# A change to a kernel

A Trainium2 kernel in raw Bass for eight cores. Each change is traced through the code before it is run; then its result is given, and at the end why.

## The inputs

From the reference program:

~~~python
kernel_name = 'mk_recurrent_d1_jaxref_2048_f9881f'
def setup_inputs(seed: int = 0):
    np.random.seed(seed)
    _w = jnp.asarray
    def _L0_attn_setup():
        import jax, jax.numpy as jnp
        import numpy as np
        H = 16
        KVH = 4
        D = 128
        HID = 2048
        EPS = 1e-06
        GROUPS = H // KVH
        def elu_plus_one(x):
            return jax.nn.elu(x) + 1.0
        def _repeat_kv(x, b, s):
            x = x.reshape(b, s, KVH, 1, D)
            x = jnp.broadcast_to(x, (b, s, KVH, GROUPS, D))
            return x.reshape(b, s, H * D)
        def _split_heads(x, b, s, nh):
            return x.reshape(b, s, nh, D).transpose(0, 2, 1, 3)
        key = jax.random.key(seed)
        ks = jax.random.split(key, 8)
        s = 0.02
        return {'hidden_states': jax.random.normal(ks[0], (2, 4096, HID), jnp.float32), 'Wq': jax.random.normal(ks[1], (H * D, HID), jnp.float32) * s, 'bq': jnp.zeros((H * D,), jnp.float32), 'Wk': jax.random.normal(ks[2], (KVH * D, HID), jnp.float32) * s, 'bk': jnp.zeros((KVH * D,), jnp.float32), 'Wv': jax.random.normal(ks[3], (KVH * D, HID), jnp.float32) * s, 'bv': jnp.zeros((KVH * D,), jnp.float32), 'Wo': jax.random.normal(ks[4], (HID, H * D), jnp.float32) * s}
    _L0_attn_in = _L0_attn_setup()
    def _L0_ffn_setup():
        import jax, jax.numpy as jnp
        import numpy as np
        @jax.custom_vjp
        def ste_sign(x):
            return jnp.sign(x)
        def _ste_fwd(x):
            return (jnp.sign(x), None)
        def _ste_bwd(_, g):
            return (g,)
        ste_sign.defvjp(_ste_fwd, _ste_bwd)
        D_MODEL = 2048
        D_HIDDEN = 8192
        key = jax.random.key(seed)
        k_x, k_up, k_dn = jax.random.split(key, 3)
        x = jax.random.normal(k_x, (2, 2048, D_MODEL), dtype=jnp.float32)
        up_weight = jax.random.normal(k_up, (D_HIDDEN, D_MODEL), dtype=jnp.float32) * 0.02
        down_weight = jax.random.normal(k_dn, (D_MODEL, D_HIDDEN), dtype=jnp.float32) * 0.02
        up_scale = jnp.ones((D_HIDDEN,), dtype=jnp.float32)
        down_scale = jnp.ones((D_MODEL,), dtype=jnp.float32)
        output_scale = jnp.ones((1,), dtype=jnp.float32)
        return {'x': x, 'up_weight': up_weight, 'down_weight': down_weight, 'up_scale': up_scale, 'down_scale': down_scale, 'output_scale': output_scale}
    _L0_ffn_in = _L0_ffn_setup()
    _d = {
        "L0_attn_hidden_states": _L0_attn_in["hidden_states"],
        "L0_attn_Wq": _L0_attn_in["Wq"],
        "L0_attn_bq": _L0_attn_in["bq"],
        "L0_attn_Wk": _L0_attn_in["Wk"],
        "L0_attn_bk": _L0_attn_in["bk"],
        "L0_attn_Wv": _L0_attn_in["Wv"],
        "L0_attn_bv": _L0_attn_in["bv"],
        "L0_attn_Wo": _L0_attn_in["Wo"],
        "L0_ffn_up_weight": _L0_ffn_in["up_weight"],
        "L0_ffn_down_weight": _L0_ffn_in["down_weight"],
        "L0_ffn_up_scale": _L0_ffn_in["up_scale"],
        "L0_ffn_down_scale": _L0_ffn_in["down_scale"],
        "L0_ffn_output_scale": _L0_ffn_in["output_scale"],
    }
    _x0 = _d["L0_attn_hidden_states"]
    _d["L0_attn_hidden_states"] = jax.random.normal(jax.random.fold_in(jax.random.key(seed), 1), (4, 4096, 2048), dtype=_x0.dtype)
    del _x0
    return _d
~~~

## The kernel

This version passes the check below. Parts that the changes do not touch are left out, as marked.

~~~python
import numpy as np
from contextlib import ExitStack
import concourse.bass as bass
import concourse.mybir as mybir
from concourse.bass_utils import run_bass_kernel_spmd
F32 = mybir.dt.float32
BF16 = mybir.dt.bfloat16
FP8 = mybir.dt.float8e4
AF = mybir.ActivationFunctionType
ALU = mybir.AluOpType
B, S, DM, H, KVH, DH = 4, 4096, 2048, 16, 4, 8192
KD = KVH * 128
# ... lines 13 to 15 left out
T = S // 2
NSUB = S // 128
NOWN = T // 128
NG = DM // 512
KB = 1024
NQ = H // 2
# ... lines 22 to 28 stand in the diff
W1 = dict(p1="a11", p2="a12", p3="s4", p4="a22", p5="s1", p6="s2", p7="s3")
X1 = dict(p1="b11", p2="b21", p3="b22", p4="t4", p5="t1", p6="t2", p7="t3")
# ... lines 31 to 43 stand in the diff
def build():
    nc = bass.Bass("TRN2", target_bir_lowering=False)
# ... lines 46 to 50 left out
    wo_pre = ext("wo_pre", [4, 128, 8 * 1024])
    up_pre = ext("up_pre", [HC, 128, DM])
    dn_pre = ext("dn_pre", [NJ, 128, 4 * 1024])
# ... lines 54 to 62 left out
    aS = ext("aS", [14, 128, 8 * 512], "Internal", BF16)
    hS = ext("hS", [4, 14, 128, 8 * 512], "Internal", BF16)
    wS = ext("wS", [4, 7, 128, 8 * 1024], "Internal", FP8)
    sS = ext("sS", [T // 128, NG, 128, 512], "Internal", BF16)
    with ExitStack() as top:
        def sem(name):
            return top.enter_context(nc.semaphore(name))
# ... lines 70 to 88 left out
        r0 = sb("r0", [128, 7 * 16 * KB // 2], BF16)
        r1 = sb("r1", [128, 92 * KB // 2], BF16)
        def part(slab, kb0, nbytes, dt):
            b0 = int(kb0 * KB)
            piece = slab[:, b0 // 2:(b0 + nbytes) // 2]
            return piece if dt == BF16 else piece.bitcast(dt)
# ... lines 95 to 105 left out
        bk_bc = part(r1, 88, 2 * KB, F32)
        bv_bc = part(r1, 90, 2 * KB, F32)
        BUNPOS = dict(a11=0, a12=1, a21=2, s1=2, a22=3, s2=4, s3=5, s4=6)
        def bun(g, name):
# ... lines 110 to 120 stand in the diff
        hst_blocks = part(r1, 59, 4 * KB, BF16)
        hst_sums = part(r1, 63, 8 * KB, BF16)
        a11 = [part(r1, 71, 2 * KB, BF16), part(r1, 89, 2 * KB, BF16)]
        c_s1 = part(r1, 73, 4 * KB, F32)
# ... lines 125 to 129 left out
        rec = [part(r1, 38 + 2 * i, 2 * KB, F32) for i in range(2)]
        e_q = part(r1, 85, 4 * KB, F32)
        hr = [part(r1, k, 8 * KB, BF16) for k in (28, 0, 42, 14)]
        acc1 = ([part(r0, 96 + 2 * i, 2 * KB, F32) for i in range(8)] +
# ... lines 134 to 140 stand in the diff
        s_ld = [part(r0, 56 + i, KB, BF16) for i in range(4)]
        t_g = ([part(r0, 80 + 2 * i, 2 * KB, F32) for i in range(4)] +
               [part(r1, 81 + 2 * i, 2 * KB, F32) for i in range(4)])
        x_ld = [part(r0, 88 + 2 * i, 2 * KB, F32) for i in range(4)]
        with ExitStack() as pa:
            ps_tr = [pa.enter_context(nc.psum_tensor(f"ps_tr{i}", [128, DM], BF16))
                     for i in range(2)]
            ps_k = pa.enter_context(nc.psum_tensor("ps_k", [128, 512], F32))
            ps_v = pa.enter_context(nc.psum_tensor("ps_v", [128, 512], F32))
            ps_kv = pa.enter_context(nc.psum_tensor("ps_kv", [128, KD], F32))
            ps_ks = pa.enter_context(nc.psum_tensor("ps_ks", [128, KVH], F32))
        PA = top.enter_context(nc.psum_tensor("psA", [128, 1024], F32))
        PB = top.enter_context(nc.psum_tensor("psB", [128, 1024], F32))
# ... lines 154 to 156 left out
        CHAIN = dict(p1=PA, p2=PA, p6=PB, p7=PB, p4=PB, p5=PC, p3=PC)
        BK = [PA[:, 0:512], PA[:, 512:1024], PB[:, 0:512], PB[:, 512:1024],
# ... lines 159 to 171 left out
        xn_s = sem("xn_s")
# ... lines 173 to 188 left out
        p_s = {p: sem(f"{p}_s") for p in PROD1}
# ... lines 190 to 204 left out
        rel_s = sem("rel_s")
        hsum_s = sem("hsum_s")
# ... lines 207 to 216 stand in the diff
        hused_s = sem("hused_s")
        wd_in = [sem(f"wd_in{i}") for i in range(8)]
        wused_s = sem("wused_s")
        mm2_s = sem("mm2_s")
# ... lines 221 to 227 stand in the diff
        t1_s = sem("t1_s")
        tmul_s = sem("tmul_s")
# ... lines 230 to 232 left out
        y_out = [sem(f"y_out{i}") for i in range(8)]
        def xn_dst(st):
            if st < NOWN:
                half = r0[:, (st // 8) * 16384:(st // 8 + 1) * 16384]
# ... lines 237 to 241 left out
            tile = [a11[g % 2], hst("a22"), hst("a12"), hst("a21")][r // 2]
            return tile[:, (r % 2) * 512:(r % 2 + 1) * 512]
# ... lines 244 to 258 stand in the diff
                if st == 0:
                    e.wait_ge(ident_s, 2)
                if st >= 2:
                    e.wait_ge(fm_s, st - 1)
                for dc in range(DC):
                    mm = e.transpose(ps_tr[st % 2][:, dc * 128:(dc + 1) * 128],
                                     xn_tm[st % 3][:, dc * 128:(dc + 1) * 128], ident[:])
                mm.then_inc(tr_s, 1)
            def kv_sum(st):
# ... lines 268 to 272 left out
                for kh in range(KVH):
                    first = st == 0 and kh == 0
                    final = st == NSUB - 1 and kh == KVH - 1
                    cols = slice(kh * 128, (kh + 1) * 128)
# ... lines 277 to 386 left out
            def bank_free(stage, pi, tq, b):
                k = group(stage, pi, tq)
                if k == 0:
                    if b == 0:
                        e.wait_ge(rel_s, 4 * (NU - 1) + 1)
                        e.wait_ge(attn_s, 8 * NQ)
                    elif b == 2:
                        e.wait_ge(c21_s, NPAIR)
                    elif b == 4:
                        e.wait_ge(c12_s, NPAIR)
# ... lines 397 to 413 stand in the diff
                            e.wait_ge(wo_in[WOPOS[p]], 64)
                        else:
                            e.wait_ge(wot_s, dict(p5=4, p6=8, p7=12, p4=16)[p])
                    return wo_b[WOPOS[p]]
                i = pi * 4 + kt
                if tq == 0:
                    e.wait_ge(wd_in[i % 8], 16 * (i // 8 + 1))
                return wd[i % 8]
            def bank_product(b, h, w, first, final):
                tt, piece = b // 2, b % 2
                for c in range(8):
                    mm = e.matmul(
                        BK[b],
                        hr[h % 4][:, c * 512 + tt * 128:c * 512 + (tt + 1) * 128],
                        w[:, c * 1024 + piece * 512:c * 1024 + (piece + 1) * 512],
                        start=(first and c == 0), stop=(final and c == 7))
                return mm
            for stage in range(2):
                n_kt = KT[stage]
                for k in range(14):
# ... lines 434 to 447 stand in the diff
                        e.wait_ge(h_in[h % 4], 16 * (h // 4 + 1))
                        w = second_operand(stage, pi, tq, kt)
                        for b in range(8):
                            if kt == 0:
                                bank_free(stage, pi, tq, b)
                            mm = bank_product(b, h, w, kt == 0, kt == n_kt - 1)
                            if kt == n_kt - 1:
                                mm.then_inc(mm2_s, 1)
                            elif b == 7:
                                mm.then_inc(hused_s, 1)
        def vector_program(e):
# ... lines 459 to 482 left out
            def x_sum(k):
                quarter, which = k // 4, k % 4
                cols = slice(quarter * 2048, (quarter + 1) * 2048)
                def q(name):
                    return x_block(name)[:, cols]
                if k == 0:
                    e.wait_ge(vps_s, NOWN)
# ... lines 490 to 495 stand in the diff
                    op = e.tensor_tensor(q("t1"), q("b12"), q("b11"), ALU.subtract)
                elif which == 2:
                    op = e.tensor_tensor(q("t2"), q("b22"), q("t1"), ALU.subtract)
                else:
                    op = e.tensor_tensor(q("t4"), q("b21"), q("t2"), ALU.subtract)
# ... lines 501 to 609 left out
            def attn_mult(g, r):
                n = 8 * g + r
                e.wait_ge(rec_s, n + 1)
                e.wait_ge(pm_s, n + 1)
                if r == 0 and g >= 2:
                    e.wait_ge(a11_out[g % 2], 16 * (g // 2))
                if r == 2 and g >= 1:
                    e.wait_ge(blk_out, 16 * g)
                    e.wait_ge(hsum_s, 4 * g)
                e.tensor_tensor(attn_dst(n), PM[:, :], rec[n % 2], ALU.mult).then_inc(attn_s, 1)
            w_sums(0)
            for g in range(NPAIR):
# ... lines 622 to 640 left out
                if old is not None:
                    attn_mult(old, 4)
# ... lines 643 to 652 stand in the diff
                    h_sums_first(old)
                if NQ < g < NPAIR - 1:
# ... lines 655 to 669 left out
            def wo_sum(k):
                which, cols = k // 4, slice(k % 4 * 2048, (k % 4 + 1) * 2048)
                b11, b21, b12, b22, t2, t1 = [w[:, cols] for w in wo_b]
                if which == 0:
                    if k == 0:
                        e.wait_ge(wo_in[0], 64)
                        e.wait_ge(wo_in[2], 64)
                    op = e.tensor_tensor(t1, b12, b11, ALU.subtract)
                elif which == 1:
                    if k == 4:
                        e.wait_ge(wo_in[3], 64)
                    e.wait_ge(wot_s, k - 3)
                    op = e.tensor_tensor(t2, b22, t1, ALU.subtract)
                elif which == 2:
                    op = e.tensor_tensor(b12, b22, b12, ALU.subtract)
                else:
                    if k == 12:
                        e.wait_ge(mm2_s, 8 * group(0, 2, 0))
                    e.wait_ge(wot_s, k - 7)
                    op = e.tensor_tensor(b21, b21, t2, ALU.subtract)
                op.then_inc(wot_s, 1)
            def finish(n):
                k, t = n % 4, t_g[n % 8]
# ... lines 693 to 768 stand in the diff
                e.wait_ge(aggr, st + 1)
                if st >= 4:
# ... lines 771 to 773 left out
                e.activation(rstd[sl][:], lnv[sl][:], AF.Exp, scale=-0.5).then_inc(rstd_s, 1)
            def ln_apply(st):
                e.wait_ge(negmr_s, st + 1)
                if st >= 3:
# ... lines 778 to 783 stand in the diff
            e.dma_start(bk_bc, bk_d[0:1, :].broadcast_to([128, KD])).then_inc(smalls_in, 16)
            e.dma_start(bv_bc, bv_d[0:1, :].broadcast_to([128, KD])).then_inc(smalls_in, 16)
# ... lines 786 to 790 left out
            for st in range(NSUB):
                if st + 3 < NSUB:
                    ln_rstd(st + 3)
                e.wait_ge(kneg_s, st + 1)
# ... lines 795 to 800 stand in the diff
                    e.wait_ge(sk_s, NSUB)
                elif g <= NQ:
                    e.wait_ge(sq_s, 4 * (g - 1) + 3)
                else:
                    e.wait_ge(rel_s, 4 * (g - 1 - NQ) + 3)
                e.copy(c_s1, PA[:, :]).then_inc(s1_s, 1)
            def copy_c11(g):
                e.wait_ge(p_s["p2"], g + 1)
# ... lines 809 to 822 left out
            def recip(g, r):
# ... lines 824 to 829 left out
                e.activation(rec[n % 2], rec[n % 2], AF.Exp, scale=-1.0).then_inc(rec_s, 1)
            def sign_w(g, half):
                if half == 0:
# ... lines 833 to 846 stand in the diff
                    e.wait_ge(p_s["p2"], g + 1)
                    e.wait_ge(a11_out[g % 2], 16 * (g // 2))
                    e.wait_ge(hsum_s, 4 * (g - 1))
                    op = e.activation(a11[g % 2], PA[:, :], AF.Relu, scale=usc[:, f:f + 1])
                else:
# ... lines 852 to 855 left out
                    op = e.activation(hst(["a11", "a22", "a12", "a21"][k]), CQ[k], AF.Relu,
                                      scale=usc[:, f:f + 1])
                op.then_inc(rel_s, 1)
            for g in range(NPAIR):
                old = g - 1 if 1 <= g <= NQ else None
# ... lines 861 to 871 left out
                if old is not None:
                    recip(old, 7)
                if NQ <= g + 1 < NPAIR:
                    sign_w(g + 1, 0)
                if g >= NQ:
# ... lines 877 to 884 stand in the diff
                    exp_q(g, 1)
                    recip(g, 2)
                    exp_q(g, 2)
                else:
                    relu(g, 1)
# ... lines 890 to 896 stand in the diff
                    y_out[n % 8], 16)
            for stage in range(2):
                for tq in range(2):
                    for b in range(8):
                        pos = tq * 8 + b
                        e.wait_ge(mm2_s, 8 * group(stage, 0, tq) + b + 1)
                        if stage == 0:
                            if pos == 8:
                                e.wait_ge(blk_out, 16 * NPAIR)
# ... lines 906 to 912 stand in the diff
                        e.wait_ge(tmul_s, n + 1)
                        e.activation(t_g[n % 8], t_g[n % 8], AF.Silu,
                                     scale=os_bc[:]).then_inc(silu_s, 1)
# ... lines 916 to 919 left out
        def gpsimd_program(e):
            for i in range(4):
                cols = slice(i * 4 * KD, (i + 1) * 4 * KD)
# ... lines 923 to 928 left out
            for i in range(4):
                cols = slice(i * 4 * KD, (i + 1) * 4 * KD)
                e.dma_start(wvb[:, cols], wv_cm[:, cols]).then_inc(wv_in[i], 16)
            def load_w(g):
# ... lines 933 to 940 left out
                else:
                    e.wait_ge(p_s["p3"], g - 1 if g <= NQ + 1 else g - 2)
                for half in range(2):
                    if g < NQ:
                        src = wq_pre[g + half * NQ, :, :]
                    else:
# ... lines 947 to 976 stand in the diff
                if g == NQ:
                    load_w(NQ + 1)
                elif g > NQ and g + 2 < NPAIR:
# ... lines 980 to 1012 stand in the diff
                e.dma_start(s_ld[k], sS[tok, nn, :, :]).then_inc(s_in[k], 16)
                e.dma_start(x_ld[k], x_own[tok * 128:(tok + 1) * 128, cols]).then_inc(xr_in[k], 16)
            def residual(n):
                k, t = n % 4, t_g[n % 8]
                e.wait_ge(gs_s, n + 1)
                e.wait_ge(xr_in[k], 16 * (n // 4 + 1))
                e.tensor_tensor(t, t, x_ld[k], ALU.add).then_inc(yadd_s, 1)
# ... lines 1020 to 1025 left out
        def sync_program(e):
            def x_load(st):
                sl = st % 3
                src = x_own if st < NOWN else x_oth
                rows = (st % NOWN) * 128
                if st >= 3:
# ... lines 1032 to 1037 stand in the diff
            e.wait_ge(wk_in[3], 16)
            x_load(2)
            e.wait_ge(wv_in[1], 16)
            for st in range(NSUB):
                if st == 1:
# ... lines 1043 to 1048 stand in the diff
                else:
                    i = g - NQ
                    dst = hS[i // 8, b0:b0 + nb, :, i % 8 * 512:(i % 8 + 1) * 512]
                return dst.rearrange("b p n -> p b n")
            def a11_store(g):
                if g < NQ:
                    e.wait_ge(attn_s, 8 * g + 2)
                else:
                    e.wait_ge(rel_s, 4 * (g - NQ) + 1)
                e.dma_start(act_view(g, 12, 2), a11[g % 2].rearrange(
                    "p (b n) -> p b n", b=2)).then_inc(a11_out[g % 2], 16)
            def blocks_store(g):
                if g < NQ:
                    e.wait_ge(attn_s, 8 * g + 6)
                else:
                    e.wait_ge(rel_s, 4 * (g - NQ) + 3)
                e.dma_start(act_view(g, 0, 4), hst_blocks.rearrange(
                    "p (b n) -> p b n", b=4)).then_inc(blk_out, 16)
            def sums_store(g):
# ... lines 1068 to 1078 stand in the diff
                    e.wait_ge(sum_out, 16 * NQ)
                    e.wait_ge(a11_out[0], 16 * (NQ // 2))
                    e.wait_ge(a11_out[1], 16 * (NQ // 2))
                    e.wait_ge(p_s["p3"], NPAIR - 2)
                elif h == 1:
                    e.wait_ge(p_s["p3"], NPAIR - 1)
                elif h == 2:
                    e.wait_ge(jsg_s, 2 * NJ)
                elif h == 3:
                    e.wait_ge(p_s["p3"], NPAIR)
                elif h >= 4:
                    k = h - 4
                    if k < NHO:
                        e.wait_ge(mm2_s, 8 * (k + 1))
                    else:
                        k -= NHO
                        full = k // 4
                        if k % 4 == 3:
                            e.wait_ge(mm2_s, 8 * (NHO + full + 1))
                        else:
                            e.wait_ge(hused_s, 3 * full + k % 4 + 1)
                if h == NHO:
                    e.wait_ge(blk_out, 16 * NPAIR)
                    e.wait_ge(sum_out, 16 * NPAIR)
                    e.wait_ge(a11_out[0], 16 * (NPAIR // 2))
# ... lines 1104 to 1151 stand in the diff
                k = h - NHO
                pi, tq, kt = k // 8, k // 4 % 2, k % 4
                if tq == 0 and pi + 1 < 7:
# ... lines 1155 to 1157 left out
            for k in range(8):
                e.wait_ge(y_out[k], 16 * (NE // 8))
# ... lines 1160 to 1172 left out
    wo_b = Wo.T.reshape(2, 8, 128, 2, 1024).transpose(0, 3, 2, 1, 4).reshape(2, 2, 128, 8 * 1024)
# ... lines 1174 to 1177 left out
        wo_pre=np.ascontiguousarray(
            np.stack([wo_b[0, 0], wo_b[1, 0], wo_b[0, 1], wo_b[1, 1]])),
        up_pre=np.ascontiguousarray(
            up.reshape(HC, 128, DC, 128).transpose(0, 3, 2, 1).reshape(HC, 128, DM)),
        dn_pre=np.ascontiguousarray(np.concatenate(
            [dn_b[0, :, :, 0], dn_b[1, :, :, 0], dn_b[1, :, :, 1], dn_b[0, :, :, 1]], axis=2)),
# ... lines 1184 to 1216 left out
~~~

## The check

Each version is built for the chip and then run in the instruction-level simulator with its race detector on. The run must end, and the outputs must be finite and agree with the reference within bounds. A version can fail by a data race, a semaphore race, a deadlock, NaN or inf, wrong values, a read of memory that it has not written, or a refusal by the build. The simulator fills memory that was never written with NaN and refuses most reads of bytes that still belong to an earlier tile.

## Change 1, to the kernel above

~~~diff
--- before.py
+++ after.py
@@ -22,7 +22,8 @@
 NU = HC // 2
 NPAIR = NQ + NU
 NJ = NU
-J0 = 6
+NKV = 6
+J0 = 9
 SLOT = [g % 2 if g < NQ else (g - NQ) % 3 for g in range(NPAIR)]
 LOADS = [sum(1 for k in range(g + 1) if SLOT[k] == SLOT[g]) for g in range(NPAIR)]
 PROD1 = ["p1", "p6", "p2", "p7", "p5", "p4", "p3"]
@@ -31,13 +32,18 @@
 RPOS = dict(b11=0, b21=1, b12=2, t1=2, b22=3, t2=4, t3=5, t4=6)
 NSLOT = {8: 0, 9: 1, 12: 2, 13: 3, 1: 4, 2: 5, 4: 6, 5: 7}
 MSLOT = {10: 0, 11: 1, 0: 2, 1: 3, 3: 4, 4: 5, 6: 6, 7: 7}
-PROD2 = ["p1", "p2", "p6", "p7", "p5", "p4", "p3"]
+PROD2 = [["p1", "p2", "p3", "p6", "p5", "p7", "p4"],
+         ["p1", "p2", "p6", "p7", "p5", "p4", "p3"]]
 HBLK = dict(p2=0, p4=1, p5=2, p6=3, p7=4, p3=5, p1=6)
 WBLK = dict(p1=0, p2=1, p3=2, p7=3, p5=4, p6=5, p4=6)
 WOPOS = dict(p1=0, p2=1, p3=3, p6=4, p7=2, p5=5, p4=1)
-EMIT = dict(p2=0, p5=1, p4=2, p3=3)
-SUMS = dict(p6=0, p7=1, p5=2)
+EMIT = [dict(p2=0, p5=1, p7=2, p4=3), dict(p2=0, p5=1, p4=2, p3=3)]
+LOWER = [("p7", "p4"), ("p5", "p4")]
+RIGHT = [("p5", "p7"), ("p5", "p3")]
+SUMS = [dict(p3=0, p6=1, p5=2, p7=3), dict(p6=0, p7=1, p5=2)]
 KT = [1, 4]
+LAST = [(b, kt) for b in range(2) for kt in range(3)] + [(0, 3), (1, 3)] + [
+    (b, kt) for b in range(2, 8) for kt in range(4)]
 NHO = 14
 NHD = 56
 NE = 64
@@ -110,11 +116,15 @@
             return part(r1, 14 * SLOT[g] + 2 * BUNPOS[name], 2 * KB, BF16)
         def bun_tile(g, half):
             return part(r1, 14 * SLOT[g] + 4 * half, 4 * KB, BF16)
-        jraw = part(r1, 42, 8 * KB, BF16)
         JFPOS = dict(b11=0, b21=1, b22=2, b12=3, t3=3, t1=4, t2=5, t4=6)
-        jf_all = part(r1, 50, 7 * KB, FP8)
-        def jf(name):
-            return part(r1, 50 + JFPOS[name], KB, FP8)
+        def job_raw(k, half):
+            slab, kb0 = (r0, 64 + 8 * (k % 2)) if k < NKV else (r1, 42)
+            return part(slab, kb0 + 4 * half, 4 * KB, BF16)
+        def job_sign(k, kb0, n):
+            slab, base = (r0, 96 + 8 * (k % 2)) if k < NKV else (r1, 50)
+            return part(slab, base + kb0, n * KB, FP8)
+        def jf(k, name):
+            return job_sign(k, JFPOS[name], 1)
         HPOS = dict(a21=0, a12=1, a22=2, s1=3, s2=4, s3=5, s4=6)
         def hst(name):
             return part(r1, 57 + 2 * HPOS[name], 2 * KB, BF16)
@@ -134,7 +144,7 @@
                 [part(r1, 57 + 2 * i, 2 * KB, F32) for i in range(8)])
         acc3 = [part(r1, k, 2 * KB, F32)
                 for k in (8, 10, 12, 22, 24, 26, 36, 38, 40, 50, 52, 54, 73, 75, 77, 79)]
-        s_st = [part(r1, 85 + i, KB, BF16) for i in range(4)]
+        s_st = [part(r1, 81 + i, KB, BF16) for i in range(8)]
         wo_b = [part(r0, 16 * i, 16 * KB, BF16) for i in range(6)]
         wd = [part(r0, k, 8 * KB, FP8) for k in (0, 8, 16, 24, 32, 40, 64, 72)]
         dsb = part(r0, 48, 8 * KB, F32)
@@ -207,10 +217,10 @@
         a11_out = [sem(f"a11_out{i}") for i in range(2)]
         blk_out = sem("blk_out")
         sum_out = sem("sum_out")
-        j_in = sem("j_in")
+        j_in = [sem(f"j_in{i}") for i in range(2)]
         jsg_s = sem("jsg_s")
         jt_s = sem("jt_s")
-        j_out = sem("j_out")
+        j_out = [sem(f"j_out{i}") for i in range(2)]
         wo_in = [sem(f"wo_in{i}") for i in range(4)]
         wot_s = sem("wot_s")
         h_in = [sem(f"h_in{i}") for i in range(4)]
@@ -221,7 +231,7 @@
         eva_s = sem("eva_s")
         evd_s = sem("evd_s")
         se_s = sem("se_s")
-        s_out = [sem(f"s_out{i}") for i in range(4)]
+        s_out = [sem(f"s_out{i}") for i in range(8)]
         dsb_in = sem("dsb_in")
         s_in = [sem(f"s_in{i}") for i in range(4)]
         xr_in = [sem(f"xr_in{i}") for i in range(4)]
@@ -244,15 +254,18 @@
         def attn_head(n):
             g, r = n // 8, n % 8
             return g + NQ if r // 2 in (1, 2) else g
+        def job_of(g):
+            return g - J0 + NKV if J0 <= g < J0 + NJ - NKV else None
         def group(stage, pi, tq):
             return stage * 14 + pi * 2 + tq
         def sums_before(stage, p, tq):
-            return ((stage * 3 + SUMS[p]) * 2 + tq) * 8
-        def emission(p, pos):
+            return ((stage * len(SUMS[0]) + SUMS[stage][p]) * 2 + tq) * 8
+        def emission(stage, n):
+            p = [q for q in EMIT[stage] if EMIT[stage][q] == n // 16][0]
+            pos = n % 16
             tq, tt, piece = pos // 8, pos % 8 // 2, pos % 2
-            tok = tq * 4 + tt + (8 if p in ("p5", "p4") else 0)
-            n = piece + (2 if p in ("p5", "p3") else 0)
-            return tok, n
+            tok = tq * 4 + tt + (8 if p in LOWER[stage] else 0)
+            return tok, piece + (2 if p in RIGHT[stage] else 0)
         def tensor_program(e):
             def transposes(st):
                 e.wait_ge(xn_s, st + 1)
@@ -397,17 +410,17 @@
                     return
                 before = k - 1
                 bs, bp, bt = before // 14, before % 14 // 2, before % 2
-                name = PROD2[bp]
+                name = PROD2[bs][bp]
                 if name == "p1":
                     e.wait_ge(eva_s, (bs * 2 + bt) * 8 + b + 1)
-                elif name in SUMS:
+                elif name in SUMS[bs]:
                     e.wait_ge(evd_s, sums_before(bs, name, bt) + b + 1)
                 elif bs == 0:
-                    e.wait_ge(se_s, EMIT[name] * 16 + bt * 8 + b + 1)
-                else:
-                    e.wait_ge(t1_s, EMIT[name] * 16 + bt * 8 + b + 1)
+                    e.wait_ge(se_s, EMIT[0][name] * 16 + bt * 8 + b + 1)
+                else:
+                    e.wait_ge(t1_s, EMIT[1][name] * 16 + bt * 8 + b + 1)
             def second_operand(stage, pi, tq, kt):
-                p = PROD2[pi]
+                p = PROD2[stage][pi]
                 if stage == 0:
                     if tq == 0:
                         if p in ("p1", "p2", "p3"):
@@ -434,14 +447,15 @@
                     pi, tq = k // 2, k % 2
                     h0 = k * n_kt + stage * NHO
                     if stage == 1 and k == 13:
-                        for b in range(8):
-                            bank_free(stage, pi, tq, b)
-                            for kt in range(n_kt):
-                                if b == 0:
-                                    e.wait_ge(h_in[(h0 + kt) % 4], 16 * ((h0 + kt) // 4 + 1))
-                                w = second_operand(stage, pi, tq, kt)
-                                mm = bank_product(b, h0 + kt, w, kt == 0, kt == n_kt - 1)
-                            mm.then_inc(mm2_s, 1)
+                        for b, kt in LAST:
+                            if kt == 0:
+                                bank_free(stage, pi, tq, b)
+                            if b == 0:
+                                e.wait_ge(h_in[(h0 + kt) % 4], 16 * ((h0 + kt) // 4 + 1))
+                            w = second_operand(stage, pi, tq, kt)
+                            mm = bank_product(b, h0 + kt, w, kt == 0, kt == n_kt - 1)
+                            if kt == n_kt - 1:
+                                mm.then_inc(mm2_s, 1)
                         continue
                     for kt in range(n_kt):
                         h = h0 + kt
@@ -490,6 +504,11 @@
                     e.wait_ge(fm_s, NOWN)
                 else:
                     e.wait_ge(xs_s, k)
+                if k == 2:
+                    e.wait_ge(jsg_s, 2 * NKV)
+                elif k == 3:
+                    for i in range(2):
+                        e.wait_ge(j_out[i], 16 * (NKV // 2))
                 if which == 0:
                     op = e.tensor_tensor(q("t3"), q("b22"), q("b12"), ALU.subtract)
                 elif which == 1:
@@ -643,10 +662,10 @@
                     attn_mult(old, 5)
                 if g < NQ - 1:
                     w_sums(g + 1)
+                if old is not None:
+                    attn_mult(old, 6)
                 if g < NQ:
                     sq(g, 0)
-                if old is not None:
-                    attn_mult(old, 6)
                 u3(g)
                 if old is not None:
                     attn_mult(old, 7)
@@ -693,76 +712,97 @@
                 e.wait_ge(silu_s, n + 1)
                 e.wait_ge(s_in[k], 16 * (n // 4 + 1))
                 e.tensor_tensor(t, t, s_ld[k], ALU.mult).then_inc(gs_s, 1)
-            def emit(stage, p, pos, bank, acc):
-                n = EMIT[p] * 16 + pos
-                k = n % 4
-                if stage == 0:
-                    if n >= 4:
-                        e.wait_ge(s_out[k], 16 * (n // 4))
-                    e.tensor_tensor(s_st[k], bank, acc, ALU.add).then_inc(se_s, 1)
-                else:
-                    if n == 0:
-                        for i in range(4):
-                            e.wait_ge(s_out[i], 16 * (NE // 4))
-                    if n >= 8:
-                        e.wait_ge(y_out[n % 8], 16 * (n // 8))
-                    e.tensor_tensor(t_g[n % 8], bank, acc, ALU.add).then_inc(t1_s, 1)
+            def emit_s(p, pos, bank, acc):
+                n = EMIT[0][p] * 16 + pos
+                k = n % 8
+                if n >= 8:
+                    e.wait_ge(s_out[k], 16 * (n // 8))
+                e.tensor_tensor(s_st[k], bank, acc, ALU.add).then_inc(se_s, 1)
+            def emit_t(p, pos, bank, acc):
+                n = EMIT[1][p] * 16 + pos
+                if n == 0:
+                    for i in range(8):
+                        e.wait_ge(s_out[i], 16 * (NE // 8))
+                if n >= 8:
+                    e.wait_ge(y_out[n % 8], 16 * (n // 8))
+                e.tensor_tensor(t_g[n % 8], bank, acc, ALU.add).then_inc(t1_s, 1)
             def scale(p, pos):
-                n = EMIT[p] * 16 + pos
-                tok, nn = emission(p, pos)
+                n = EMIT[1][p] * 16 + pos
+                tok, nn = emission(1, n)
                 if n == 0:
                     e.wait_ge(dsb_in, 16)
                 e.wait_ge(t1_s, n + 1)
                 e.tensor_tensor(t_g[n % 8], t_g[n % 8], dsb[:, nn * 512:(nn + 1) * 512],
                                 ALU.mult).then_inc(tmul_s, 1)
-            for stage in range(2):
-                for pi, p in enumerate(PROD2):
-                    for tq in range(2):
-                        if p == "p1":
-                            continue
-                        for b in range(8):
-                            pos = tq * 8 + b
-                            done = 8 * group(stage, pi, tq) + b + 1
-                            e.wait_ge(mm2_s, done)
-                            bank = BK[b]
-                            if p == "p2":
-                                e.wait_ge(eva_s, stage * 16 + pos + 1)
-                                if stage == 0 and pos == 0:
-                                    e.wait_ge(a11_out[0], 16 * (NPAIR // 2))
-                                    e.wait_ge(a11_out[1], 16 * (NPAIR // 2))
-                                emit(stage, p, pos, bank, acc1[pos])
-                            elif p == "p6":
-                                e.tensor_tensor(acc1[pos], bank, acc1[pos],
-                                                ALU.add).then_inc(evd_s, 1)
-                            elif p == "p7":
-                                if stage == 0 and pos == 0:
-                                    e.wait_ge(rel_s, 4 * NU)
-                                    e.wait_ge(j_out, 16 * NJ)
-                                e.tensor_tensor(acc3[pos], bank, acc1[pos],
-                                                ALU.add).then_inc(evd_s, 1)
-                            elif p == "p5":
-                                emit(stage, p, pos, bank, acc3[pos])
-                                e.tensor_tensor(acc1[pos], bank, acc1[pos],
-                                                ALU.add).then_inc(evd_s, 1)
-                            elif p == "p4":
-                                emit(stage, p, pos, bank, acc3[pos])
-                            else:
-                                emit(stage, p, pos, bank, acc1[pos])
-                            if stage == 0:
-                                if p == "p2" and tq == 0 and b >= 4:
-                                    wo_sum(b - 4)
-                                elif p == "p2" and tq == 1 and 2 <= b < 6:
-                                    wo_sum(b + 2)
-                                elif p == "p6" and tq == 0 and b >= 4:
-                                    wo_sum(4 + b)
-                                elif p == "p6" and tq == 1 and b >= 4:
-                                    wo_sum(8 + b)
-                            elif p in EMIT:
-                                scale(p, pos)
-                                if pos >= 1:
-                                    finish(EMIT[p] * 16 + pos - 1)
-                    if stage == 1 and p in EMIT:
-                        finish(EMIT[p] * 16 + 15)
+            for pi, p in enumerate(PROD2[0]):
+                for pos in range(16):
+                    if p == "p1":
+                        continue
+                    tq, b = pos // 8, pos % 8
+                    bank = BK[b]
+                    e.wait_ge(mm2_s, 8 * group(0, pi, tq) + b + 1)
+                    if p == "p2":
+                        e.wait_ge(eva_s, pos + 1)
+                        if pos == 0:
+                            e.wait_ge(rel_s, 4 * NU)
+                            e.wait_ge(a11_out[0], 16 * (NPAIR // 2))
+                            e.wait_ge(a11_out[1], 16 * (NPAIR // 2))
+                        emit_s(p, pos, bank, acc1[pos])
+                    elif p == "p3":
+                        if pos == 0:
+                            e.wait_ge(j_out[0], 16 * (NJ // 2))
+                            e.wait_ge(j_out[1], 16 * (NJ // 2))
+                        e.tensor_tensor(acc3[pos], bank, acc1[pos], ALU.add).then_inc(evd_s, 1)
+                    elif p == "p6":
+                        e.wait_ge(evd_s, sums_before(0, "p3", 0) + pos + 1)
+                        e.tensor_tensor(acc3[pos], bank, acc3[pos], ALU.add)
+                        e.tensor_tensor(acc1[pos], bank, acc1[pos], ALU.add).then_inc(evd_s, 1)
+                    elif p == "p5":
+                        e.wait_ge(evd_s, sums_before(0, "p6", 0) + pos + 1)
+                        emit_s(p, pos, bank, acc3[pos])
+                        e.wait_ge(se_s, EMIT[0]["p5"] * 16 + pos + 1)
+                        e.tensor_tensor(acc3[pos], bank, acc1[pos], ALU.add).then_inc(evd_s, 1)
+                    elif p == "p7":
+                        e.wait_ge(evd_s, sums_before(0, "p5", 0) + pos + 1)
+                        emit_s(p, pos, bank, acc3[pos])
+                        e.tensor_tensor(acc1[pos], bank, acc1[pos], ALU.add).then_inc(evd_s, 1)
+                    else:
+                        e.wait_ge(evd_s, sums_before(0, "p7", 0) + pos + 1)
+                        emit_s(p, pos, bank, acc1[pos])
+                    if b >= 4:
+                        if p == "p2" and tq == 1:
+                            wo_sum(b - 4)
+                        elif p == "p3":
+                            wo_sum(4 * tq + b)
+                        elif p == "p6" and tq == 0:
+                            wo_sum(8 + b)
+            for pi, p in enumerate(PROD2[1]):
+                for pos in range(16):
+                    if p == "p1":
+                        continue
+                    tq, b = pos // 8, pos % 8
+                    bank = BK[b]
+                    e.wait_ge(mm2_s, 8 * group(1, pi, tq) + b + 1)
+                    if p == "p2":
+                        e.wait_ge(eva_s, 16 + pos + 1)
+                        emit_t(p, pos, bank, acc1[pos])
+                    elif p == "p6":
+                        e.tensor_tensor(acc1[pos], bank, acc1[pos], ALU.add).then_inc(evd_s, 1)
+                    elif p == "p7":
+                        e.tensor_tensor(acc3[pos], bank, acc1[pos], ALU.add).then_inc(evd_s, 1)
+                    elif p == "p5":
+                        emit_t(p, pos, bank, acc3[pos])
+                        e.tensor_tensor(acc1[pos], bank, acc1[pos], ALU.add).then_inc(evd_s, 1)
+                    elif p == "p4":
+                        emit_t(p, pos, bank, acc3[pos])
+                    else:
+                        emit_t(p, pos, bank, acc1[pos])
+                    if p in EMIT[1]:
+                        scale(p, pos)
+                        if pos >= 1:
+                            finish(EMIT[1][p] * 16 + pos - 1)
+                if p in EMIT[1]:
+                    finish(EMIT[1][p] * 16 + 15)
         def scalar_program(e):
             def ln_rstd(st):
                 sl = st % 4
@@ -778,6 +818,15 @@
                     e.wait_ge(tr_s, st - 2)
                 e.activation(xn_tm[st % 3], x_t[st % 3], AF.Identity,
                              scale=rstd[st % 4][:], bias=negmr[st % 4][:]).then_inc(xn_s, 1)
+            def sign_job(k, half):
+                if half == 0:
+                    e.wait_ge(j_in[k % 2], 32 * (k // 2 + 1))
+                    if k >= NKV:
+                        e.wait_ge(j_out[(k - 1) % 2], 16 * ((k - 1) // 2 + 1))
+                    elif k >= 2:
+                        e.wait_ge(j_out[k % 2], 16 * (k // 2))
+                e.activation(job_sign(k, 2 * half, 2), job_raw(k, half), AF.Sign,
+                             saturate=False).then_inc(jsg_s, 1)
             e.dma_start(bq_t[:], bq_d[:, :]).then_inc(smalls_in, 16)
             e.dma_start(usc[:], us_d[:, :]).then_inc(smalls_in, 16)
             e.dma_start(os_bc[:], os_d[0:1, :].broadcast_to([128, 1])).then_inc(smalls_in, 16)
@@ -795,6 +844,8 @@
                 e.activation(ke[st % 2], ke[st % 2], AF.Exp).then_inc(ke_s, 1)
                 if st + 3 < NSUB:
                     ln_apply(st + 3)
+                if 2 <= st < 2 + 2 * NKV:
+                    sign_job((st - 2) // 2, st % 2)
             def copy_s1(g):
                 e.wait_ge(p_s["p1"], g + 1)
                 if g == 0:
@@ -833,14 +884,6 @@
                     e.wait_ge(w_in[SLOT[g]], 32 * LOADS[g])
                 tile = bun_tile(g, half)
                 e.sign(tile, tile).then_inc(sgn_s, 1)
-            def sign_job(k):
-                e.wait_ge(j_in, 32 * (k + 1))
-                if k >= 1:
-                    e.wait_ge(j_out, 16 * k)
-                for half in range(2):
-                    e.activation(part(r1, 50 + 2 * half, 2 * KB, FP8),
-                                 jraw[:, half * 2048:(half + 1) * 2048], AF.Sign,
-                                 saturate=False).then_inc(jsg_s, 1)
             def relu(g, k):
                 f = g - NQ + (NU if k in (1, 2) else 0)
                 if k == 0:
@@ -877,8 +920,9 @@
                     relu(g, 0)
                 if NQ <= g + 1 < NPAIR:
                     sign_w(g + 1, 1)
-                if J0 + 1 <= g <= J0 + NJ:
-                    sign_job(g - 1 - J0)
+                if job_of(g - 1) is not None:
+                    sign_job(job_of(g - 1), 0)
+                    sign_job(job_of(g - 1), 1)
                 if g < NQ:
                     recip(g, 0)
                     recip(g, 1)
@@ -890,7 +934,7 @@
                     relu(g, 2)
                     relu(g, 3)
             def y_store(n):
-                tok, nn = emission([q for q in EMIT if EMIT[q] == n // 16][0], n % 16)
+                tok, nn = emission(1, n)
                 cols = slice(nn * 512, (nn + 1) * 512)
                 e.wait_ge(yadd_s, n + 1)
                 e.dma_start(y_d[tok * 128:(tok + 1) * 128, cols], t_g[n % 8]).then_inc(
@@ -906,7 +950,7 @@
                                 e.wait_ge(sum_out, 16 * NPAIR)
                                 e.wait_ge(a11_out[0], 16 * (NPAIR // 2))
                         else:
-                            e.wait_ge(se_s, EMIT["p3"] * 16 + pos + 1)
+                            e.wait_ge(se_s, EMIT[0]["p4"] * 16 + pos + 1)
                         e.copy(acc1[pos], BK[b]).then_inc(eva_s, 1)
                 if stage == 1:
                     for n in range(NE):
@@ -947,30 +991,33 @@
                         src = up_pre[g - NQ + half * NU, :, :]
                     e.dma_start(bun_tile(g, half), src).then_inc(w_in[SLOT[g]], 16)
             def load_job(k):
-                if k == 0:
+                if k < NKV:
+                    e.wait_ge(xn_s, 3 + 2 * k)
+                    if k >= 2:
+                        e.wait_ge(jsg_s, 2 * (k - 1))
+                elif k == NKV:
                     e.wait_ge(vps_s, NSUB)
                 else:
                     e.wait_ge(jsg_s, 2 * k)
                 for half in range(2):
                     cols = slice(half * 2048, (half + 1) * 2048)
-                    e.dma_start(jraw[:, cols], dn_pre[k, :, cols]).then_inc(j_in, 16)
+                    e.dma_start(job_raw(k, half), dn_pre[k, :, cols]).then_inc(j_in[k % 2], 16)
             def job_sum(k, i):
                 if i == 0:
                     e.wait_ge(jsg_s, 2 * (k + 1))
-                    op = e.tensor_tensor(jf("t1"), jf("b12"), jf("b11"), ALU.subtract,
-                                         saturate=False)
                 else:
                     e.wait_ge(jt_s, 4 * k + i)
-                    if i == 1:
-                        op = e.tensor_tensor(jf("t2"), jf("b22"), jf("t1"), ALU.subtract,
-                                         saturate=False)
-                    elif i == 2:
-                        op = e.tensor_tensor(jf("t4"), jf("b21"), jf("t2"), ALU.subtract,
-                                         saturate=False)
-                    else:
-                        op = e.tensor_tensor(jf("t3"), jf("b22"), jf("b12"), ALU.subtract,
-                                         saturate=False)
-                op.then_inc(jt_s, 1)
+                out, one, two = [("t1", "b12", "b11"), ("t2", "b22", "t1"),
+                                 ("t4", "b21", "t2"), ("t3", "b22", "b12")][i]
+                e.tensor_tensor(jf(k, out), jf(k, one), jf(k, two), ALU.subtract,
+                                saturate=False).then_inc(jt_s, 1)
+            for k in range(NKV):
+                load_job(k)
+                if k >= 1:
+                    for i in range(4):
+                        job_sum(k - 1, i)
+            for i in range(4):
+                job_sum(NKV - 1, i)
             load_w(0)
             load_w(1)
             for g in range(NPAIR):
@@ -980,33 +1027,30 @@
                     load_w(g + 2)
                 elif 1 <= g < NQ:
                     load_w(g + 1)
-                if J0 + 2 <= g <= J0 + NJ + 1:
-                    job_sum(g - 2 - J0, 3)
-                if J0 <= g < J0 + NJ:
-                    load_job(g - J0)
-                if J0 + 1 <= g <= J0 + NJ:
-                    job_sum(g - 1 - J0, 0)
-                    job_sum(g - 1 - J0, 1)
-                    job_sum(g - 1 - J0, 2)
+                if job_of(g - 2) is not None:
+                    job_sum(job_of(g - 2), 3)
+                if job_of(g) is not None:
+                    load_job(job_of(g))
+                if job_of(g - 1) is not None:
+                    for i in range(3):
+                        job_sum(job_of(g - 1), i)
                 if g == NQ:
                     load_w(NQ + 2)
-            for i, blk in enumerate((0, 1, 2, 3)):
-                if i == 0:
-                    e.wait_ge(p_s["p1"], NPAIR)
-                elif i == 1:
-                    e.wait_ge(p_s["p3"], NPAIR)
-                else:
-                    e.wait_ge(mm2_s, 8 * (i - 1))
+            for blk in (0, 1, 3, 2):
+                if blk == 2:
+                    e.wait_ge(mm2_s, 8)
+                else:
+                    e.wait_ge(p_s[{0: "p1", 1: "p2", 3: "p3"}[blk]], NPAIR)
                 for k in range(4):
                     cols = slice(k * 2048, (k + 1) * 2048)
-                    e.dma_start(wo_b[blk][:, cols], wo_pre[i, :, cols]).then_inc(wo_in[i], 16)
+                    e.dma_start(wo_b[blk][:, cols], wo_pre[blk, :, cols]).then_inc(wo_in[blk], 16)
             e.wait_ge(mm2_s, 8 * NHO)
             e.dma_start(dsb, ds_d[0:1, :].broadcast_to([128, DM])).then_inc(dsb_in, 16)
-            for k in range(4):
-                e.wait_ge(s_out[k], 16 * (NE // 4))
+            for k in range(8):
+                e.wait_ge(s_out[k], 16 * (NE // 8))
             def gate_loads(n):
                 k = n % 4
-                tok, nn = emission([q for q in EMIT if EMIT[q] == n // 16][0], n % 16)
+                tok, nn = emission(1, n)
                 cols = slice(nn * 512, (nn + 1) * 512)
                 if n >= 4:
                     e.wait_ge(yadd_s, n - 3)
@@ -1032,6 +1076,11 @@
                     e.wait_ge(xn_s, st - 2)
                     e.wait_ge(aggr, st - 2)
                 e.dma_start(x_t[sl], src[rows:rows + 128, :]).then_inc(x_in[sl], 16)
+            def job_store(k):
+                e.wait_ge(jt_s, 4 * (k + 1))
+                dst = wS[k // 8, :, :, k % 8 * 1024:(k % 8 + 1) * 1024]
+                e.dma_start(dst.rearrange("b p n -> p b n"), job_sign(k, 0, 7).rearrange(
+                    "p (b n) -> p b n", b=7)).then_inc(j_out[k % 2], 16)
             x_load(0)
             e.wait_ge(wk_in[1], 16)
             x_load(1)
@@ -1043,6 +1092,8 @@
                     e.wait_ge(wv_in[3], 16)
                 if st + 3 < NSUB:
                     x_load(st + 3)
+                if 9 <= st < 9 + 2 * NKV and st % 2:
+                    job_store((st - 9) // 2)
             def act_view(g, b0, nb):
                 if g < NQ:
                     dst = aS[b0:b0 + nb, :, g * 512:(g + 1) * 512]
@@ -1068,11 +1119,6 @@
                 e.wait_ge(hsum_s, 4 * (g + 1))
                 e.dma_start(act_view(g, 4, 8), hst_sums.rearrange(
                     "p (b n) -> p b n", b=8)).then_inc(sum_out, 16)
-            def job_store(k):
-                e.wait_ge(jt_s, 4 * (k + 1))
-                dst = wS[k // 8, :, :, k % 8 * 1024:(k % 8 + 1) * 1024]
-                e.dma_start(dst.rearrange("b p n -> p b n"), jf_all.rearrange(
-                    "p (b n) -> p b n", b=7)).then_inc(j_out, 16)
             def h_load(h):
                 if h == 0:
                     e.wait_ge(blk_out, 16 * NQ)
@@ -1104,48 +1150,48 @@
                     e.wait_ge(a11_out[1], 16 * (NPAIR // 2))
                 if h < NHO:
                     pi, tq = h // 2, h % 2
-                    src = aS[HBLK[PROD2[pi]] * 2 + tq, :, :]
+                    src = aS[HBLK[PROD2[0][pi]] * 2 + tq, :, :]
                 else:
                     k = h - NHO
                     pi, tq, kt = k // 8, k // 4 % 2, k % 4
-                    src = hS[kt, HBLK[PROD2[pi]] * 2 + tq, :, :]
+                    src = hS[kt, HBLK[PROD2[1][pi]] * 2 + tq, :, :]
                 e.dma_start(hr[h % 4], src).then_inc(h_in[h % 4], 16)
             for g in range(NPAIR):
-                if J0 + 2 <= g <= J0 + NJ + 1:
-                    job_store(g - 2 - J0)
+                if job_of(g - 2) is not None:
+                    job_store(job_of(g - 2))
                 if g >= 1:
                     blocks_store(g - 1)
+                    if g == NPAIR - 1:
+                        h_load(1)
                     sums_store(g - 1)
-                if g == NPAIR - 1:
+                a11_store(g)
+                if g == NPAIR - 2:
                     h_load(0)
-                a11_store(g)
-                if g == NPAIR - 1:
-                    h_load(1)
+                    h_load(2)
             blocks_store(NPAIR - 1)
             sums_store(NPAIR - 1)
-            h_load(2)
             h_load(3)
             def wd_load(i):
                 pi, kt = i // 4, i % 4
                 if i == 0:
-                    e.wait_ge(j_out, 16 * NJ)
+                    e.wait_ge(j_out[0], 16 * (NJ // 2))
+                    e.wait_ge(j_out[1], 16 * (NJ // 2))
                     e.wait_ge(mm2_s, 8 * group(0, 6, 0))
                 if pi >= 2:
                     e.wait_ge(mm2_s, 8 * group(1, pi - 1, 0))
-                e.dma_start(wd[i % 8], wS[kt, WBLK[PROD2[pi]], :, :]).then_inc(wd_in[i % 8], 16)
+                e.dma_start(wd[i % 8], wS[kt, WBLK[PROD2[1][pi]], :, :]).then_inc(wd_in[i % 8], 16)
             def s_store(n):
-                p = [q for q in EMIT if EMIT[q] == n // 16][0]
-                tok, nn = emission(p, n % 16)
+                tok, nn = emission(0, n)
                 e.wait_ge(se_s, n + 1)
-                e.dma_start(sS[tok, nn, :, :], s_st[n % 4]).then_inc(s_out[n % 4], 16)
-            for pi, p in enumerate(PROD2):
+                e.dma_start(sS[tok, nn, :, :], s_st[n % 8]).then_inc(s_out[n % 8], 16)
+            for pi, p in enumerate(PROD2[0]):
                 for tq in range(2):
                     h = pi * 2 + tq
-                    if p in EMIT:
+                    if p in EMIT[0]:
                         for b in range(8):
-                            s_store(EMIT[p] * 16 + tq * 8 + b)
+                            s_store(EMIT[0][p] * 16 + tq * 8 + b)
                     h_load(h + 4)
-                if p == "p4":
+                if p == "p7":
                     for i in range(4):
                         wd_load(i)
             for h in range(NHO, NHO + NHD):
~~~

### Trace

**Step 1. The hunks in order.**
- Constants: NKV=6, J0=9; PROD2, EMIT, LOWER, RIGHT, SUMS become per stage. Stage 0 order is now p1,p2,p3,p6,p5,p7,p4. WOPOS is context, unchanged. LAST is new.
- job_raw/job_sign: jobs 0 to 5 use r0 at 64 and 96 KB, double buffered; later jobs use r1 at 42 and 50.
- s_st grows to 8 tiles at r1 81..88; s_out to 8 semaphores; j_in and j_out to 2 each.
- job_of is new; sums_before and emission are rewritten.
- bank_free, second_operand and the last group index the new tables.
- x_sum waits on jsg_s and j_out; attn_mult(old,6) moves before sq.
- The vector stage loops are rewritten, with wo_sum at new places.
- Scalar: sign_job runs in phase A; eva waits on p4.
- GpSimd: jobs run before load_w; wo loads go in order 0,1,3,2.
- Sync: job_store runs in phase A; h_load(0..2) issue earlier; wd_load now follows p7; s_store uses 8 slots.

**Step 2. Job numbering.** DH=8192 gives HC=64 if chunks are 128 wide, so NU=NJ=32 and NPAIR=40, which agrees with `hS` holding 4×8 chunks. job_of(9)=6 and job_of(34)=31; job_of(35) is None. Jobs 0..5 plus 6..31 cover all 32.

**Step 3. Can j_in or j_out be met by the wrong DMA?** load_job(2) waits jsg_s≥2, so both signs of job 0 have passed j_in[0]≥32 before the next increments there. Job 6 waits j_in[0]≥128 (jobs 0,2,4,6, 32 each). sign_job(2) waits j_out[0]≥16, so store 2 cannot overlap store 0. sign_job(6) waits j_out[1]≥48. The counts agree.

**Step 4. r0 64..112 in phase A.** t2 (position 4, 64..80 KB) is first written at x_sum k=2 after jsg_s≥12, and t4 (96..112) at k=3 after both j_out≥48. t3 at 80..96 does not touch the job tiles. What else used 64..112 before st=16 stands in left-out lines. job_store(5) is issued at st=19 after x_load(22), which needs xn_s≥20. The call site of x_sum(3) is left out, so nothing is concluded against it.

**Step 5. Stage 0 algebra.** acc1=p1. p2 emits p1+p2. p3: acc3=p1+p3. p6: acc3+=p6, acc1+=p6. p5 emits p1+p3+p6+p5 (upper right), then acc3=p1+p6+p5. p7 emits p1+p6+p5+p7 (lower right: p7 is in both LOWER[0] and RIGHT[0]), acc1+=p7. p4 emits p1+p6+p7+p4 (lower left). These are the four Winograd blocks, and emission(0,n) places them so.

**Step 6. Hazards in that loop.** p5 waits evd_s for its p6, emits from acc3, then waits se_s≥16+pos+1 before overwriting acc3. p7 waits evd_s of p5, p4 that of p7. In p6 the first op has no increment; the second follows it in VectorE's FIFO, and its evd_s increment is what frees the bank. sums_before(0,"p7",1)+8=64, and stage 1 starts at 4·16=64. se_s order p2,p5,p7,p4 matches EMIT[0], and stage 1's copy waits se_s≥48+pos+1, after p4 has read acc1[pos].

**Step 7. wo loads and sums.** wo_in[blk] now carries the block's own index, and earlier i equalled blk. Sums 0..3 run in p2 tq=1, 4..7 in p3 tq=0, 8..11 in p3 tq=1, 12..15 in p6 tq=0. PE needs 8 for p6, 4 for p5, 12 for p7, 16 for p4; each is produced before its product without a cycle. wo_sum(12) waits mm2_s≥32, when p2 has finished reading b21, and rewrites wo_b[1] in place as t4.

**Step 8. Early h_load.** hr[0] at r1 28 lies in weight slot 2, last used by g=37 (29%3=2); the wait is p3≥38. hr[1] at 0 lies in slot 0, last used at g=38; the wait is p3≥39. hr[2] at 42 waits jsg_s≥64. At g=39, sums_store(38) stands behind h_load(1), which needs only PE progress through g=38. No cycle appears.

**Step 9. s_st.** Tiles 81..88 KB end at 89, where a11[1] begins. The first emit waits rel_s≥128 and both a11_out. t_g reuses 81..88 only after all eight s_out reach 128. This holds.

**Step 10. wd_load under the new product order.** The sync code is `if p == "p7": for i in range(4): wd_load(i)`, and p7 is at pi=5. The only waits in wd_load for i=0..3 are j_out, and `e.wait_ge(mm2_s, 8 * group(0, 6, 0))` at i=0. group(0,6,0)=12, so that is mm2_s≥96: groups 0..11 done, meaning p1 through p7.

Which product is left? Groups 12 and 13 are PROD2[0][6]="p4". second_operand returns `wo_b[WOPOS[p]]` with p4=1, so PE reads wo_b[1], r0 16..32 KB, throughout groups 12 and 13.

Where do the four loads land? wd starts at (0,8,16,24,...), 8 KB each. wd[2] is r0 16..24 and wd[3] is r0 24..32: exactly the two halves of wo_b[1].

Is something else in the way? Preceding sync instructions are the p7 s_stores, n=32..47, needing se_s≥48, which follows group 11; and h_load(15), with k=11 and mm2_s≥96. Neither mentions group 12 or 13. The s_stores of p4 and the wait for its products come after the loads in sync's order. wd_load(2) and wd_load(3) add no wait, because pi=0.

Formerly p3 came last, and it reads wo_b[3] at 48..64, which no wd tile touches; p4 sat at pi=5, finished when mm2_s reached 96. The wait stayed while the product moved.

So two DMAs write FP8 down-weights into 16..32 KB while matmuls of p4 read BF16 t4 there, with no semaphore between. Group 12 begins around the same moment as the loads, and group 13 re-reads the tile. The Trainium skill's DMA page gives completion semaphores as the ordering; issue order across PE and a sync queue gives none.

**Step 11. Remaining places.** LAST runs (b,kt) for banks 0 and 1 over kt 0..2, then kt=3, then banks 2..7; h_in waits occur for b=0 at each kt, before bank 1 uses that kt. mm2_s order stays 0,1,2..7. gate_loads uses emission(1,n), consistent with y_store.

**Step 12. Weighing.** The arithmetic, counts and slot reuse hold on the printed lines. The unordered overwrite of wo_b[1] by wd[2] and wd[3] is present on every schedule. Wrong values could also follow, but the race detector should report the conflicting accesses as they happen, well before outputs are compared. The forecast is a data race on r0 16..32 KB between sync's weight loads and the p4 matmuls.

Verdict before the run: it fails with a data race (chance of passing: 4 in 100).

### Result

The version failed with a data race.

~~~text
RaceCondition: Single-core race (core 0)
WRITE(r0) without proper synchronization with prior op READ(r0) which is PE instruction #7185, but this WRITE is only synchronized with PE instructions through #7168. The current op is SDMA packets on HWDGE queue of SP (qSPDynamicHW) engines 0,1,2,3,4,5,6,7,8,9,10,11,12,13,14,15 (#250 on engine 0).
Prior Instruction I-8167 :  PE Matmult out=[dt.float32@psB_set:[[1024, 128], [1, 512]]] in=[dt.bfloat16@r0_set+8192:[[57344, 128], [1, 512]], dt.bfloat16@r1_set+14464:[[47104, 128], [1, 128]]] start_tensor_calc=True stop_tensor_calc=False tile_size=(128, 128) tile_position=(0, 0) 
Current Instruction I-18737 :  SP DMACopy out=[dt.float8e4@r0_set+16384:[[114688, 128], [1, 8192]]] in=[dt.float8e4@wS_set+14680064:[[8192, 128], [1, 8192]]] queue=qSPDynamicHW mode=Copy oob_is_err=True cce_op=AluOpType.bypass single_packet=False ant_dge_precooked=True  update:S[wd_in2]+=16
~~~

## Trying a fix

Step 10 found this fault. The WRITE at r0 byte 16384 is `wd[2]` from wd_load(2); the READ at bf16 element 8192 is p4's `wo_b[1]`. Reordering `wd` keeps the early loads: its second pair takes `wo_b[2]`, finished with p7, and leaves `wo_b[1]` to the later loads.

~~~diff
--- before.py
+++ after.py
@@ -147,5 +147,5 @@
         s_st = [part(r1, 81 + i, KB, BF16) for i in range(8)]
         wo_b = [part(r0, 16 * i, 16 * KB, BF16) for i in range(6)]
-        wd = [part(r0, k, 8 * KB, FP8) for k in (0, 8, 16, 24, 32, 40, 64, 72)]
+        wd = [part(r0, k, 8 * KB, FP8) for k in (0, 8, 32, 40, 16, 24, 64, 72)]
         dsb = part(r0, 48, 8 * KB, F32)
         s_ld = [part(r0, 56 + i, KB, BF16) for i in range(4)]
~~~

The first four weight tiles now cover `wo_b[0]` and `wo_b[2]`, whose last reads by p1 and p7 lie within mm2_s ≥ 96. The tiles at 16 and 24 KB come after the product loop, behind h_load(17), which waits for mm2_s ≥ 112. With those reads covered, and every count the same, no new overlap or deadlock appears. The remaining risk is a fault in stage 1 that the early stop hid, such as in `LAST` or the gate tiles. Chance of passing: 87 in 100.

The patched version passed the check.

The run confirms that reordering `wd` removes the race; nothing ran on a chip. The patch cures the fault and gives up neither the early loads nor a line of the change. The forecast's "last reads by p1" is false for `wo_b[0]`: `wo_sum(0)` to `wo_sum(3)` read b11 during p2, still before 96 through `wot_s`. The call that loads `wd[4]` and `wd[5]` is left out, so its place is inferred.

## Why change 1 failed

A load into a reused slot needs a wait that covers the slot's last reader when that reader is another engine's instruction. Before change 1 the wait for `8 * group(0, 6, 0)` gave that, because p4 stood ahead of group 12; change 1 makes p4 groups 12 and 13 and keeps the wait. For a chip, the Trainium skill's architecture page says that engines run in parallel and synchronize only through semaphores, so the weights that p4 reads could be overwritten there; that was not run.

The trace in hindsight. Step 10 decided it and holds. Recounted: `h_load(15)` needs 96, `sums_before(0,"p7",1)`+8=64, `job_of(34)`=31, and sign_job(6) waits 128 and 48; all agree with the code. Step 4 left the call site of `x_sum(3)` and earlier users of r0 64 to 112 KB open, as left-out lines; that the patched version passes with those lines untouched settles it for the simulator. The trace named no second fault, and the run showed none.

To carry over. When a change reorders products whose operands share slots with later loads, recount every group-number wait against the products that it no longer covers, and compare the byte ranges of their operands with each tile loaded after that wait.
